# A change to a kernel

A Trainium2 kernel in Tile for eight cores. Each change is traced through the code before it is run; then its result is given, and at the end why.

## The inputs

From the reference program:

~~~python
kernel_name = 'mk_adj_ffn_d1_adj_r2_12a894'
_drawn_inputs = setup_float32
def setup_float32(seed: int=0):
    np.random.seed(seed)
    _w = jnp.asarray
    def _rec_inputs():
        import jax
        import jax.numpy as jnp
        _gk = jax.random.key(0)
        x = -0.0005207 + 1.001 * jax.random.normal(jax.random.fold_in(_gk, 1), (4096, 128), jnp.float32)
        _a = jax.random.bernoulli(jax.random.fold_in(_gk, 2), 0.00195312, (4096, 4096))
        _af = _a.astype(jnp.float32)
        adj = _af
        return (x, adj)
    x, adj = _rec_inputs()
    def _L0_gnn_setup():
        import jax, jax.numpy as jnp
        import numpy as np
        N, M, D = (4096, 4096, 128)
        GAMMA = 0.1
        NEG = -9000000000000000.0
        XAVIER_GAIN = 1.414
        key = jax.random.key(0)
        k1, k2, k3, k4, k5 = jax.random.split(key, 5)
        input1 = jax.random.normal(k1, (N, D), dtype=jnp.float32)
        input2 = jax.random.normal(k2, (M, D), dtype=jnp.float32)
        adj = (jax.random.uniform(k3, (N, M)) < 0.004).astype(jnp.float32)
        std = XAVIER_GAIN * float(np.sqrt(2.0 / (D + 1)))
        a1 = jax.random.normal(k4, (D, 1), dtype=jnp.float32) * std
        a2 = jax.random.normal(k5, (D, 1), dtype=jnp.float32) * std
        return {'input1': input1, 'input2': input2, 'adj': adj, 'a1': a1, 'a2': a2}
    _L0_gnn_all = _L0_gnn_setup()
    _L0_gnn_in = {k: v for k, v in _L0_gnn_all.items() if k in ('input2', 'a1', 'a2')}
    del _L0_gnn_all
    def _L0_ffn_setup():
        import jax, jax.numpy as jnp
        import numpy as np
        IN_CH = 128
        OUT_CH = 128
        key = jax.random.key(0)
        kx, kw, kb = jax.random.split(key, 3)
        x = jax.random.normal(kx, (8, 2048, IN_CH), dtype=jnp.float32)
        bound = 1.0 / np.sqrt(IN_CH)
        weight = jax.random.uniform(kw, (OUT_CH, IN_CH), dtype=jnp.float32, minval=-bound, maxval=bound)
        bias = jax.random.uniform(kb, (OUT_CH,), dtype=jnp.float32, minval=-bound, maxval=bound)
        return {'x': x, 'weight': weight, 'bias': bias}
    _L0_ffn_all = _L0_ffn_setup()
    _L0_ffn_in = {k: v for k, v in _L0_ffn_all.items() if k in ('weight', 'bias')}
    del _L0_ffn_all
    return {'x': x, 'adj': adj, 'L0_gnn_input2': _L0_gnn_in['input2'], 'L0_gnn_a1': _L0_gnn_in['a1'], 'L0_gnn_a2': _L0_gnn_in['a2'], 'L0_ffn_weight': _L0_ffn_in['weight'], 'L0_ffn_bias': _L0_ffn_in['bias']}
def setup_float32(seed=0):
    import zlib
    import numpy as np
    out = dict(_drawn_inputs(seed))
    spreads = {}
    factors = {'L0_ffn_bias': 3.466}
    for name, (base, spread) in spreads.items():
        noise = np.random.default_rng([zlib.crc32(name.encode()), seed]).standard_normal(out[name].shape)
        drawn = base * np.exp(spread * noise) if base else spread * noise
        out[name] = jnp.asarray(drawn.astype(out[name].dtype))
    for name, factor in factors.items():
        out[name] = (out[name] * factor).astype(out[name].dtype)
    return out
def setup_inputs():
    return {k: jnp.asarray(v).astype(jnp.bfloat16) for k, v in setup_float32(0).items()}
~~~

## The kernel

This version passes the check below.

~~~python
import math
import concourse.bass as bass
import concourse.tile as tile
from concourse import mybir
from concourse.masks import make_identity
BF = mybir.dt.bfloat16
F32 = mybir.dt.float32
I32 = mybir.dt.int32
ALU = mybir.AluOpType
ACT = mybir.ActivationFunctionType
AX = mybir.AxisListType
ET = mybir.EngineType
PSUM = bass.MemoryType.PSUM
N_IT = 4
N_JT = 32
LOG_SCALE = 72.0 * math.log(2.0)
LN_EPS = 1e-5
T_LIMIT = 20.0
RHO_LIMIT = 2.0 ** 25
NEG_BIG = -3.0e38
N_J1 = 24
POOL_U = range(24, 32)
HALVES = ((0, 0), (0, 1), (0, 2), (1, 0), (1, 1), (1, 2), (2, 0), (2, 1), (2, 2), (3, 0), (3, 1), (3, 2))
def input_shard_spec():
    return {
        "x": (("core_a", "core_b", "hbm"), None),
        "adj": (("core_a", "core_b", "hbm"), None),
    }
def kernel(tc, ins, outs):
    nc = tc.nc
    x, adj, vin = ins["x"], ins["adj"], ins["L0_gnn_input2"]
    a1, a2, wf, bias = ins["L0_gnn_a1"], ins["L0_gnn_a2"], ins["L0_ffn_weight"], ins["L0_ffn_bias"]
    out = outs[0]
    with (
        tc.tile_pool(name="const", bufs=1) as cp,
        tc.tile_pool(name="big", bufs=1) as bp,
        tc.tile_pool(name="work", bufs=2) as wp,
        tc.tile_pool(name="dram", bufs=1, space=bass.MemoryType.DRAM) as dp,
        tc.tile_pool(name="tp", bufs=3, space=PSUM) as tpp,
        tc.tile_pool(name="acc", bufs=1, space=PSUM) as accp,
        tc.tile_pool(name="misc", bufs=1, space=PSUM) as mp,
        tc.manual_schedule(engines={ET.PE, ET.DVE, ET.Activation, ET.SP, ET.Pool}),
    ):
        nc.scalar.preload_act_table_set("natural_log_exp_and_others")
        xs = cp.tile([128, N_IT, 128], BF, name="xs")
        nc.sync.dma_start(out=xs[:], in_=x[:, :].rearrange("(t p) d -> p t d", p=128))
        a1s = cp.tile([128, 1], BF, name="a1s")
        a2s = cp.tile([128, 1], BF, name="a2s")
        nc.scalar.dma_start(out=a1s[:], in_=a1[:, :])
        nc.scalar.dma_start(out=a2s[:], in_=a2[:, :])
        ws = cp.tile([128, 128], BF, name="ws")
        nc.scalar.dma_start(out=ws[:], in_=wf[:, :])
        bs = cp.tile([1, 128], BF, name="bs")
        nc.scalar.dma_start(out=bs[:], in_=bias[:].rearrange("(a d) -> a d", a=1))
        vr = [bp.tile([128, 4, 256], BF, name=f"vr{g}") for g in range(4)]
        ar = {(it, g): bp.tile([128, 1024], BF, name=f"ar{it}_{g}") for it, g in HALVES}
        a2h = bp.tile([128, 16, 256], BF, name="a2h")
        def load_v(g):
            if g < 3:
                nc.sync.dma_start(out=vr[g][:], in_=vin[g * 1024:(g + 1) * 1024, :].rearrange("(c p q) d -> p c (q d)", p=128, q=2))
            else:
                src = vin[3072:4096, :].rearrange("(r m f q) d -> r f m (q d)", r=4, m=4, q=2)
                for r in range(4):
                    nc.sync.dma_start(out=vr[g][r * 32:(r + 1) * 32], in_=src[r])
        def load_a(it, g):
            nc.sync.dma_start(out=ar[it, g][:], in_=adj[it * 128:(it + 1) * 128, g * 1024:(g + 1) * 1024])
        def load_a2():
            src = adj[:, 3072:4096].rearrange("(c p) (r f) -> r p c f", p=32, r=4)
            for r in range(4):
                nc.sync.dma_start(out=a2h[r * 32:(r + 1) * 32], in_=src[r])
        load_v(0)
        load_a(0, 0)
        load_v(1)
        load_v(2)
        load_v(3)
        for it, g in HALVES[1:9]:
            load_a(it, g)
        load_a2()
        for it, g in HALVES[9:12]:
            load_a(it, g)
        ones = cp.tile([128, 512], BF, name="ones")
        nc.vector.memset(ones[:], 1.0)
        nls = cp.tile([128, 1], F32, name="nls")
        nc.vector.memset(nls[:], -LOG_SCALE)
        epsc = cp.tile([128, 1], F32, name="epsc")
        nc.vector.memset(epsc[:], LN_EPS)
        tiny = cp.tile([128, 1], F32, name="tiny")
        nc.vector.memset(tiny[:], 1e-30)
        ident = cp.tile([128, 128], BF, name="ident")
        make_identity(nc, ident[:])
        identf = cp.tile([128, 128], F32, name="identf")
        make_identity(nc, identf[:])
        va = []
        for g in range(4):
            vg = bp.tile([128, 8, 130], BF, name=f"va{g}")
            nc.gpsimd.memset(vg[:, :, 128:130], 1.0)
            va.append(vg)
        wm = accp.tile([128, 512], F32, name="wm", tag="acc2")
        for _ in range(7):
            nc.tensor.matmul(wm[:], lhsT=ones[:, 0:128], rhs=ones[:], start=True, stop=True)
        ea = cp.tile([128, N_JT], F32, name="ea")
        eb = cp.tile([128, N_JT], F32, name="eb")
        t_all = cp.tile([128, N_JT], F32, name="t_all")
        tps = mp.tile([128, N_JT], F32, name="tps", tag="m")
        vq = [vr[g][:].rearrange("p c (q d) -> p (c q) d", q=2) for g in range(4)]
        tvs, vTs = {}, {}
        def v_trans(g):
            tvs[g] = tpp.tile([128, 1024], BF, name="tv", tag="tp")
            for b in range(8):
                nc.tensor.transpose(tvs[g][:, b * 128:(b + 1) * 128], vq[g][:, b, :], ident[:])
        def v_evac(g, on_act):
            vTs[g] = wp.tile([128, 1024], BF, name="vT")
            if on_act:
                nc.scalar.activation(vTs[g][:], tvs[g][:], ACT.Copy)
            else:
                nc.vector.tensor_copy(out=vTs[g][:], in_=tvs[g][:])
        def v_dot(g):
            for b in range(8):
                jt = g * 8 + b
                nc.tensor.matmul(tps[:, jt:jt + 1], lhsT=vTs[g][:, b * 128:(b + 1) * 128], rhs=a2s[:],
                                 start=(jt == 0), stop=(b == 7), skip_group_check=True)
        def v_exp(h):
            hs = slice(h * 16, (h + 1) * 16)
            nc.scalar.activation(ea[:, hs], tps[:, hs], ACT.Exp, bias=nls[:])
            nc.scalar.activation(eb[:, hs], tps[:, hs], ACT.Exp, bias=nls[:], scale=0.2)
        def v_aug(g):
            nc.gpsimd.tensor_copy(out=va[g][:, :, 0:128], in_=vq[g])
        aT = [bp.tile([128, N_J1, 128], BF, name=f"aT{it}") for it in range(N_IT)]
        aTx = bp.tile([128, N_JT - N_J1, 512], BF, name="aTx")
        tpa, accs = {}, {}
        def a_trans(k):
            src = ar[HALVES[k]][:].rearrange("p (c k q) -> p c q k", c=4, q=2)
            tpa[k] = tpp.tile([128, 1024], BF, name="tpa", tag="tp")
            for b in range(8):
                nc.tensor.transpose(tpa[k][:, b * 128:(b + 1) * 128], src[:, b // 2, b % 2, :], ident[:])
        def a_evac(k):
            it, g = HALVES[k]
            nc.scalar.activation(aT[it][:, g * 8:(g + 1) * 8, :].rearrange("p a b -> p (a b)"), tpa[k][:], ACT.Copy)
        def a_trans2():
            for b in range(8):
                m, q = b // 2, b % 2
                nc.vector.transpose(out=aTx[:, b, :], in_=a2h[:, :, 64 * m + q:64 * m + 64:2])
        def product(it, jts, lhs, reg, first, last):
            if it not in accs:
                accs[it] = accp.tile([128, 512], F32, name=f"acc{it}", tag=f"acc{it}")
            for jt in jts:
                nc.tensor.matmul(accs[it][:, reg * 256:reg * 256 + 129], lhsT=lhs(jt),
                                 rhs=va[jt // 8][:, jt % 8, 0:129],
                                 start=(first and jt == 0), stop=(last and jt == N_JT - 1), skip_group_check=True)
        def agg(k):
            it, g = HALVES[k]
            product(it, range(g * 8, g * 8 + 8), lambda jt: aT[it][:, jt, :], 0, True, True)
        def agg2(it):
            product(it, range(N_J1, N_JT), lambda jt: aTx[:, jt - N_J1, it * 128:(it + 1) * 128], 0, True, True)
        a1r = cp.tile([128, 128], BF, name="a1r")
        a1f = cp.tile([128, 1], F32, name="a1f")
        st = cp.tile([128, N_IT, 6], F32, name="st")
        mv = cp.tile([128, N_IT, 2], F32, name="mv")
        rs = cp.tile([128, N_IT], F32, name="rs")
        xn = cp.tile([128, N_IT, 128], BF, name="xn")
        xT = cp.tile([128, 512], BF, name="xT")
        rho = cp.tile([128, 512], BF, name="rho")
        chk = cp.tile([128, 2], F32, name="chk")
        s_bc = cp.tile([128, 512], F32, name="s_bc")
        xmb = cp.tile([128, N_IT, 128], F32, name="xmb")
        x0 = cp.tile([128, N_IT, 128], F32, name="x0")
        us = (bp.tile([128, N_J1, 512], BF, name="u1"), bp.tile([128, N_JT - N_J1, 512], BF, name="u2"))
        def u(jt):
            return us[jt // N_J1][:, jt % N_J1, :]
        def upper(jts):
            for jt in jts:
                eng = nc.gpsimd if jt in POOL_U else nc.vector
                eng.tensor_scalar(out=u(jt), in0=rho[:], scalar1=ea[:, jt:jt + 1], scalar2=eb[:, jt:jt + 1],
                                  op0=ALU.mult, op1=ALU.max)
        for t in range(N_IT):
            nc.vector.bn_stats(out=st[:, t, :], in_=xs[:, t, :])
        for t in range(N_IT):
            nc.vector.bn_aggr(out=mv[:, t, :], in_=st[:, t, :])
        nc.scalar.activation(rs[:], mv[:, :, 1], ACT.Ln, bias=epsc[:])
        nc.scalar.activation(rs[:], rs[:], ACT.Exp, scale=-0.5)
        nc.vector.tensor_copy(out=a1f[:], in_=a1s[:])
        nc.vector.tensor_scalar(out=a1r[:], in0=ones[:, 0:128], scalar1=a1f[:], scalar2=None, op0=ALU.mult)
        v_trans(0)
        v_evac(0, False)
        a_trans(0)
        a_evac(0)
        v_trans(1)
        v_dot(0)
        for g in range(4):
            v_aug(g)
        for t in range(N_IT):
            nc.vector.tensor_scalar(out=xn[:, t, :], in0=xs[:, t, :], scalar1=mv[:, t, 0:1], scalar2=rs[:, t:t + 1],
                                    op0=ALU.subtract, op1=ALU.mult)
        tx = tpp.tile([128, 1024], BF, name="tx", tag="tp")
        for t in range(N_IT):
            nc.tensor.transpose(tx[:, t * 128:(t + 1) * 128], xn[:, t, :], ident[:])
        nc.vector.tensor_copy(out=xT[:], in_=tx[:, 0:512])
        v_evac(1, False)
        v_trans(2)
        sp = accp.tile([128, 512], F32, name="sp", tag="acc3")
        nc.tensor.matmul(sp[:], lhsT=a1r[:], rhs=xT[:], start=True, stop=True)
        nc.scalar.activation(rho[:], sp[:], ACT.Exp, scale=0.8, accum_out=chk[:, 0:1])
        agg(0)
        v_dot(1)
        v_exp(0)
        v_evac(2, False)
        a_trans(1)
        a_evac(1)
        v_trans(3)
        v_dot(2)
        wst = cp.tile([128, 8], F32, name="wst")
        wc = cp.tile([128, 128], BF, name="wc")
        nc.vector.bn_stats(out=wst[:, 0:6], in_=ws[:])
        nc.vector.bn_aggr(out=wst[:, 6:8], in_=wst[:, 0:6])
        nc.vector.tensor_scalar(out=wc[:], in0=ws[:], scalar1=wst[:, 6:7], scalar2=None, op0=ALU.subtract)
        upper(range(0, 2))
        v_evac(3, False)
        a_trans(2)
        a_evac(2)
        v_dot(3)
        v_exp(1)
        nc.scalar.activation(t_all[:], tps[:], ACT.Copy)
        agg(1)
        upper(POOL_U)
        upper(range(2, 12))
        okc = cp.tile([128, 2], BF, name="okc")
        flag = cp.tile([1, 1], I32, name="flag")
        nc.vector.tensor_reduce(out=chk[:, 1:2], in_=t_all[:], axis=AX.X, op=ALU.max, apply_absolute_value=True)
        nc.vector.tensor_scalar(out=okc[:, 0:1], in0=chk[:, 1:2], scalar1=T_LIMIT, scalar2=None, op0=ALU.is_le)
        nc.vector.scalar_tensor_tensor(out=okc[:, 1:2], in0=chk[:, 0:1], scalar=RHO_LIMIT, in1=okc[:, 0:1],
                                       op0=ALU.is_le, op1=ALU.mult)
        upper(range(12, N_J1))
        wT = cp.tile([128, 128], BF, name="wT")
        bb = cp.tile([128, 128], F32, name="bb")
        misc = None
        n_h = len(HALVES)
        for k in range(3, n_h):
            a_trans(k)
            agg(k - 1)
            a_evac(k)
            if k == 8:
                nc.scalar.activation(s_bc[:], sp[:], ACT.Copy)
                misc = mp.tile([128, 512], F32, name="misc", tag="m")
                nc.tensor.matmul(misc[0:1, 0:1], lhsT=okc[:, 1:2], rhs=ones[:, 0:1], start=True, stop=False,
                                 skip_group_check=True)
                nc.tensor.matmul(misc[:, 128:256], lhsT=ones[0:1, 0:128], rhs=bs[:], start=False, stop=True,
                                 skip_group_check=True)
                nc.scalar.activation(bb[:], misc[:, 128:256], ACT.Copy)
                nc.vector.tensor_scalar(out=flag[:], in0=misc[0:1, 0:1], scalar1=127.5, scalar2=None, op0=ALU.is_lt)
        tw = tpp.tile([128, 1024], BF, name="tw", tag="tp")
        nc.tensor.transpose(tw[:, 0:128], wc[:], ident[:])
        nc.scalar.activation(wT[:], tw[:, 0:128], ACT.Copy)
        agg(n_h - 1)
        a_trans2()
        for it in range(N_IT):
            agg2(it)
        unsafe = nc.values_load(flag[0:1, 0:1], engines=[ET.DVE, ET.SP, ET.Activation], min_val=0, max_val=1)
        with tc.If(unsafe > 0):
            t_dram = dp.tile([4096], F32, name="t_dram")
            m_dram = dp.tile([512], F32, name="m_dram")
            with tc.tile_pool(name="slow", bufs=1) as fp:
                nc.sync.dma_start(out=t_dram[0:3072].rearrange("(c p q) -> p c q", p=128, q=2),
                                  in_=t_all[:, 0:N_J1].rearrange("p (c q) -> p c q", q=2))
                for r in range(4):
                    nc.sync.dma_start(
                        out=t_dram[3072 + 256 * r:3328 + 256 * r].rearrange("(m f q) -> f m q", m=4, q=2),
                        in_=t_all[r * 32:(r + 1) * 32, N_J1:N_JT].rearrange("p (m q) -> p m q", q=2))
                t_bc = fp.tile([128, 1024], F32, name="t_bc")
                rows = fp.tile([128, 1024], BF, name="rows")
                pen = fp.tile([128, 1024], F32, name="pen")
                mt = fp.tile([128, N_IT, 4], F32, name="mt")
                for g in range(4):
                    gs = slice(g * 1024, (g + 1) * 1024)
                    nc.sync.dma_start(out=t_bc[:], in_=t_dram[gs].rearrange("(a n) -> a n", a=1).broadcast_to([128, 1024]))
                    for it in range(N_IT):
                        nc.sync.dma_start(out=rows[:], in_=adj[it * 128:(it + 1) * 128, gs])
                        nc.vector.tensor_scalar(out=pen[:], in0=rows[:], scalar1=0.0, scalar2=NEG_BIG,
                                                op0=ALU.is_le, op1=ALU.mult)
                        nc.vector.tensor_tensor(out=pen[:], in0=pen[:], in1=t_bc[:], op=ALU.add)
                        nc.vector.tensor_reduce(out=mt[:, it, g:g + 1], in_=pen[:], axis=AX.X, op=ALU.max)
                mt2 = fp.tile([128, N_IT], F32, name="mt2")
                nc.vector.tensor_reduce(out=mt2[:], in_=mt[:], axis=AX.X, op=ALU.max)
                nc.sync.dma_start(out=m_dram[:].rearrange("(t p) -> p t", p=128), in_=mt2[:])
                m = fp.tile([128, 512], F32, name="m")
                nc.sync.dma_start(out=m[:], in_=m_dram[:].rearrange("(a n) -> a n", a=1).broadcast_to([128, 512]))
                nc.vector.tensor_tensor(out=m[:], in0=m[:], in1=s_bc[:], op=ALU.add)
                nc.vector.scalar_tensor_tensor(out=m[:], in0=m[:], scalar=0.2, in1=m[:], op0=ALU.mult, op1=ALU.max)
                for jt in range(N_JT):
                    z = fp.tile([128, 512], F32, name="z")
                    nc.vector.tensor_scalar(out=z[:], in0=s_bc[:], scalar1=t_all[:, jt:jt + 1], scalar2=None, op0=ALU.add)
                    nc.vector.scalar_tensor_tensor(out=z[:], in0=z[:], scalar=0.2, in1=z[:], op0=ALU.mult, op1=ALU.max)
                    nc.vector.tensor_tensor(out=z[:], in0=z[:], in1=m[:], op=ALU.subtract)
                    nc.vector.tensor_scalar(out=z[:], in0=z[:], scalar1=0.0, scalar2=-200.0, op0=ALU.min, op1=ALU.max)
                    nc.scalar.activation(u(jt), z[:], ACT.Exp, bias=nls[:])
        ys, qs = [], []
        for it in range(N_IT):
            qs.append(wp.tile([128, 2], F32, name="q", bufs=4))
            ys.append(wp.tile([128, 128], F32, name="y", bufs=4))
            nc.scalar.activation(ys[it][:], accs[it][:, 0:128], ACT.Copy, scale=0.9)
            nc.scalar.activation(qs[it][:, 0:1], accs[it][:, 128:129], ACT.Ln, scale=0.1, bias=tiny[:])
            nc.scalar.activation(qs[it][:, 0:1], qs[it][:, 0:1], ACT.Exp, scale=-1.0)
        for it in range(N_IT):
            nc.gpsimd.tensor_scalar(out=x0[:, it, :], in0=xs[:, it, :], scalar1=mv[:, it, 0:1], scalar2=None,
                                    op0=ALU.subtract)
            nc.gpsimd.tensor_tensor(out=ys[it][:], in0=ys[it][:], in1=x0[:, it, :], op=ALU.add)
            nc.gpsimd.tensor_scalar(out=xmb[:, it, :], in0=bb[:], scalar1=mv[:, it, 0:1], scalar2=None, op0=ALU.add)
        mine = bp.tile([128, N_IT, 128], BF, name="mine")
        every = bp.tile([128, N_IT, 1024], BF, name="every")
        w = [bp.tile([128, N_JT, 128], BF, name=f"w{it}") for it in range(N_IT)]
        def weights(it):
            nc.vector.tensor_tensor(out=w[it][:, 0:N_J1, :], in0=aT[it][:], in1=us[0][:, :, it * 128:(it + 1) * 128],
                                    op=ALU.min)
        def weights2(it):
            cs = slice(it * 128, (it + 1) * 128)
            nc.vector.tensor_tensor(out=w[it][:, N_J1:, :], in0=aTx[:, :, cs], in1=us[1][:, :, cs], op=ALU.min)
        def att(it, jts):
            product(it, jts, lambda jt: w[it][:, jt, :], 1, False, True)
        J1, J2 = range(N_J1), range(N_J1, N_JT)
        zs, fs, rss, svs, zTs = {}, {}, {}, {}, {}
        incs = []
        def epi_z(it):
            num, den = accs[it][:, 256:384], accs[it][:, 384:385]
            q = qs[it]
            nc.vector.tensor_scalar(out=q[:, 1:2], in0=den, scalar1=2.0 ** -110, scalar2=q[:, 0:1],
                                    op0=ALU.max, op1=ALU.mult)
            nc.vector.reciprocal(out=q[:, 1:2], in_=q[:, 1:2])
            z = zs[it] = wp.tile([128, 128], F32, name="z")
            nc.vector.scalar_tensor_tensor(out=z[:], in0=num, scalar=q[:, 1:2], in1=ys[it][:], op0=ALU.mult, op1=ALU.add)
            sv = svs[it] = wp.tile([128, 8], F32, name="sv")
            nc.vector.bn_stats(out=sv[:, 0:6], in_=z[:])
            nc.vector.bn_aggr(out=sv[:, 6:8], in_=sv[:, 0:6])
            nc.gpsimd.tensor_tensor(out=xmb[:, it, :], in0=z[:], in1=xmb[:, it, :], op=ALU.add)
        def epi_t(it):
            t = tpp.tile([128, 512], F32, name="zT", tag="tp")
            nc.tensor.transpose(t[:, 0:128], zs[it][:], identf[:])
            zT = zTs[it] = wp.tile([128, 128], BF, name="zTs")
            nc.scalar.activation(zT[:], t[:, 0:128], ACT.Copy)
            r = rss[it] = wp.tile([128, 1], F32, name="rr")
            nc.scalar.activation(r[:], svs[it][:, 7:8], ACT.Ln, bias=epsc[:])
            nc.scalar.activation(r[:], r[:], ACT.Exp, scale=-0.5)
        def epi_f(it):
            f = fs[it] = mp.tile([128, 512], F32, name="f", tag="m")
            nc.tensor.matmul(f[:, 0:128], lhsT=zTs[it][:], rhs=wT[:], start=True, stop=True)
        with tc.collective(replica_groups=[list(range(8))], shared_outs=[every[:]], sems=N_IT) as cc:
            def epi_o(it):
                nc.vector.scalar_tensor_tensor(out=mine[:, it, :], in0=fs[it][:, 0:128], scalar=rss[it][:],
                                               in1=xmb[:, it, :], op0=ALU.mult, op1=ALU.add)
                incs.append(cc.remote_dma_broadcast_einops(every[:, it], mine[:, it], remote_sem=cc.sems[it],
                                                           repeat="R (a b) f -> S (R a) (b f)", sizes={"a": 16, "b": 8}))
            weights(0)
            weights(1)
            weights2(0)
            weights(2)
            weights2(1)
            att(0, J1)
            att(1, J1)
            att(0, J2)
            epi_z(0)
            weights(3)
            att(2, J1)
            att(1, J2)
            epi_t(0)
            weights2(2)
            epi_z(1)
            weights2(3)
            att(3, J1)
            epi_f(0)
            epi_o(0)
            epi_t(1)
            att(2, J2)
            epi_z(2)
            epi_f(1)
            epi_o(1)
            att(3, J2)
            epi_t(2)
            epi_z(3)
            epi_f(2)
            epi_t(3)
            epi_o(2)
            epi_f(3)
            epi_o(3)
            for it in range(N_IT):
                cc.wait_inc(cc.sems[it], incs[it], acquire=[every[:, it]])
                nc.sync.dma_start(out=out[:, :].rearrange("(r t a b) d -> t r a (b d)", r=8, a=16, b=8)[it],
                                  in_=every[:, it])
~~~

## The check

Each version is built for the chip and then run in the instruction-level simulator with its race detector on. The run must end, and the outputs must be finite and agree with the reference within bounds. A version can fail by a data race, a semaphore race, a deadlock, NaN or inf, wrong values, a read of memory that it has not written, or a refusal by the build. The simulator fills memory that was never written with NaN and refuses most reads of bytes that still belong to an earlier tile. Tile gives a tile its slot at its first write; tiles of one tag take their slots in the order in which the code first writes them, while other ready work may be reordered; a deadlock over slots is found when the kernel is built.

## Change 1, to the kernel above

~~~diff
--- before.py
+++ after.py
@@ -19,8 +19,8 @@
 RHO_LIMIT = 2.0 ** 25
 NEG_BIG = -3.0e38
 N_J1 = 24
-POOL_U = range(24, 32)
-HALVES = ((0, 0), (0, 1), (0, 2), (1, 0), (1, 1), (1, 2), (2, 0), (2, 1), (2, 2), (3, 0), (3, 1), (3, 2))
+POOL_U = range(25, 32)
+HALVES = ((0, 0), (0, 1), (0, 2), (0, 3), (1, 0), (1, 1), (1, 2), (2, 0), (2, 1), (2, 2), (3, 0), (3, 1), (3, 2))
 def input_shard_spec():
     return {
         "x": (("core_a", "core_b", "hbm"), None),
@@ -51,21 +51,15 @@
         ws = cp.tile([128, 128], BF, name="ws")
         nc.scalar.dma_start(out=ws[:], in_=wf[:, :])
         bs = cp.tile([1, 128], BF, name="bs")
-        nc.scalar.dma_start(out=bs[:], in_=bias[:].rearrange("(a d) -> a d", a=1))
-        vr = [bp.tile([128, 4, 256], BF, name=f"vr{g}") for g in range(4)]
+        vr = [bp.tile([128, 8, 128], BF, name=f"vr{g}") for g in range(4)]
         ar = {(it, g): bp.tile([128, 1024], BF, name=f"ar{it}_{g}") for it, g in HALVES}
-        a2h = bp.tile([128, 16, 256], BF, name="a2h")
+        a2h = bp.tile([128, 12, 256], BF, name="a2h")
         def load_v(g):
-            if g < 3:
-                nc.sync.dma_start(out=vr[g][:], in_=vin[g * 1024:(g + 1) * 1024, :].rearrange("(c p q) d -> p c (q d)", p=128, q=2))
-            else:
-                src = vin[3072:4096, :].rearrange("(r m f q) d -> r f m (q d)", r=4, m=4, q=2)
-                for r in range(4):
-                    nc.sync.dma_start(out=vr[g][r * 32:(r + 1) * 32], in_=src[r])
+            nc.sync.dma_start(out=vr[g][:], in_=vin[g * 1024:(g + 1) * 1024, :].rearrange("(p b) d -> p b d", b=8))
         def load_a(it, g):
             nc.sync.dma_start(out=ar[it, g][:], in_=adj[it * 128:(it + 1) * 128, g * 1024:(g + 1) * 1024])
         def load_a2():
-            src = adj[:, 3072:4096].rearrange("(c p) (r f) -> r p c f", p=32, r=4)
+            src = adj[128:512, 3072:4096].rearrange("(c p) (r f) -> r p c f", p=32, r=4)
             for r in range(4):
                 nc.sync.dma_start(out=a2h[r * 32:(r + 1) * 32], in_=src[r])
         load_v(0)
@@ -73,11 +67,14 @@
         load_v(1)
         load_v(2)
         load_v(3)
-        for it, g in HALVES[1:9]:
+        for it, g in HALVES[1:10]:
             load_a(it, g)
         load_a2()
-        for it, g in HALVES[9:12]:
+        for it, g in HALVES[10:]:
             load_a(it, g)
+        nc.sync.dma_start(out=bs[:], in_=bias[:].rearrange("(a d) -> a d", a=1))
+        warm = cp.tile([128, 128], BF, name="warm")
+        nc.vector.memset(warm[:], 1.0)
         ones = cp.tile([128, 512], BF, name="ones")
         nc.vector.memset(ones[:], 1.0)
         nls = cp.tile([128, 1], F32, name="nls")
@@ -96,13 +93,13 @@
             nc.gpsimd.memset(vg[:, :, 128:130], 1.0)
             va.append(vg)
         wm = accp.tile([128, 512], F32, name="wm", tag="acc2")
-        for _ in range(7):
-            nc.tensor.matmul(wm[:], lhsT=ones[:, 0:128], rhs=ones[:], start=True, stop=True)
+        for _ in range(28):
+            nc.tensor.matmul(wm[:, 0:128], lhsT=warm[:], rhs=warm[:], start=True, stop=True)
         ea = cp.tile([128, N_JT], F32, name="ea")
         eb = cp.tile([128, N_JT], F32, name="eb")
         t_all = cp.tile([128, N_JT], F32, name="t_all")
         tps = mp.tile([128, N_JT], F32, name="tps", tag="m")
-        vq = [vr[g][:].rearrange("p c (q d) -> p (c q) d", q=2) for g in range(4)]
+        vq = [vr[g][:] for g in range(4)]
         tvs, vTs = {}, {}
         def v_trans(g):
             tvs[g] = tpp.tile([128, 1024], BF, name="tv", tag="tp")
@@ -125,21 +122,20 @@
             nc.scalar.activation(eb[:, hs], tps[:, hs], ACT.Exp, bias=nls[:], scale=0.2)
         def v_aug(g):
             nc.gpsimd.tensor_copy(out=va[g][:, :, 0:128], in_=vq[g])
-        aT = [bp.tile([128, N_J1, 128], BF, name=f"aT{it}") for it in range(N_IT)]
-        aTx = bp.tile([128, N_JT - N_J1, 512], BF, name="aTx")
+        aT = [bp.tile([128, N_J1 if it else N_JT, 128], BF, name=f"aT{it}") for it in range(N_IT)]
+        aTx = bp.tile([128, N_JT - N_J1, 384], BF, name="aTx")
         tpa, accs = {}, {}
         def a_trans(k):
-            src = ar[HALVES[k]][:].rearrange("p (c k q) -> p c q k", c=4, q=2)
+            src = ar[HALVES[k]][:].rearrange("p (k b) -> p b k", b=8)
             tpa[k] = tpp.tile([128, 1024], BF, name="tpa", tag="tp")
             for b in range(8):
-                nc.tensor.transpose(tpa[k][:, b * 128:(b + 1) * 128], src[:, b // 2, b % 2, :], ident[:])
+                nc.tensor.transpose(tpa[k][:, b * 128:(b + 1) * 128], src[:, b, :], ident[:])
         def a_evac(k):
             it, g = HALVES[k]
             nc.scalar.activation(aT[it][:, g * 8:(g + 1) * 8, :].rearrange("p a b -> p (a b)"), tpa[k][:], ACT.Copy)
         def a_trans2():
             for b in range(8):
-                m, q = b // 2, b % 2
-                nc.vector.transpose(out=aTx[:, b, :], in_=a2h[:, :, 64 * m + q:64 * m + 64:2])
+                nc.vector.transpose(out=aTx[:, b, :], in_=a2h[:, :, b::8])
         def product(it, jts, lhs, reg, first, last):
             if it not in accs:
                 accs[it] = accp.tile([128, 512], F32, name=f"acc{it}", tag=f"acc{it}")
@@ -151,7 +147,7 @@
             it, g = HALVES[k]
             product(it, range(g * 8, g * 8 + 8), lambda jt: aT[it][:, jt, :], 0, True, True)
         def agg2(it):
-            product(it, range(N_J1, N_JT), lambda jt: aTx[:, jt - N_J1, it * 128:(it + 1) * 128], 0, True, True)
+            product(it, range(N_J1, N_JT), lambda jt: aTx[:, jt - N_J1, it * 128 - 128:it * 128], 0, True, True)
         a1r = cp.tile([128, 128], BF, name="a1r")
         a1f = cp.tile([128, 1], F32, name="a1f")
         st = cp.tile([128, N_IT, 6], F32, name="st")
@@ -178,6 +174,10 @@
             nc.vector.bn_aggr(out=mv[:, t, :], in_=st[:, t, :])
         nc.scalar.activation(rs[:], mv[:, :, 1], ACT.Ln, bias=epsc[:])
         nc.scalar.activation(rs[:], rs[:], ACT.Exp, scale=-0.5)
+        wst = cp.tile([128, 1], F32, name="wst")
+        wc = cp.tile([128, 128], BF, name="wc")
+        nc.scalar.activation(wc[:], ws[:], ACT.Copy, scale=1.0 / 128.0, accum_out=wst[:])
+        nc.gpsimd.tensor_scalar(out=wc[:], in0=ws[:], scalar1=wst[:], scalar2=None, op0=ALU.subtract)
         nc.vector.tensor_copy(out=a1f[:], in_=a1s[:])
         nc.vector.tensor_scalar(out=a1r[:], in0=ones[:, 0:128], scalar1=a1f[:], scalar2=None, op0=ALU.mult)
         v_trans(0)
@@ -188,6 +188,9 @@
         v_dot(0)
         for g in range(4):
             v_aug(g)
+        for it in range(N_IT):
+            nc.gpsimd.tensor_scalar(out=x0[:, it, :], in0=xs[:, it, :], scalar1=mv[:, it, 0:1], scalar2=None,
+                                    op0=ALU.subtract)
         for t in range(N_IT):
             nc.vector.tensor_scalar(out=xn[:, t, :], in0=xs[:, t, :], scalar1=mv[:, t, 0:1], scalar2=rs[:, t:t + 1],
                                     op0=ALU.subtract, op1=ALU.mult)
@@ -208,11 +211,6 @@
         a_evac(1)
         v_trans(3)
         v_dot(2)
-        wst = cp.tile([128, 8], F32, name="wst")
-        wc = cp.tile([128, 128], BF, name="wc")
-        nc.vector.bn_stats(out=wst[:, 0:6], in_=ws[:])
-        nc.vector.bn_aggr(out=wst[:, 6:8], in_=wst[:, 0:6])
-        nc.vector.tensor_scalar(out=wc[:], in0=ws[:], scalar1=wst[:, 6:7], scalar2=None, op0=ALU.subtract)
         upper(range(0, 2))
         v_evac(3, False)
         a_trans(2)
@@ -238,7 +236,7 @@
             a_trans(k)
             agg(k - 1)
             a_evac(k)
-            if k == 8:
+            if k == 6:
                 nc.scalar.activation(s_bc[:], sp[:], ACT.Copy)
                 misc = mp.tile([128, 512], F32, name="misc", tag="m")
                 nc.tensor.matmul(misc[0:1, 0:1], lhsT=okc[:, 1:2], rhs=ones[:, 0:1], start=True, stop=False,
@@ -246,25 +244,18 @@
                 nc.tensor.matmul(misc[:, 128:256], lhsT=ones[0:1, 0:128], rhs=bs[:], start=False, stop=True,
                                  skip_group_check=True)
                 nc.scalar.activation(bb[:], misc[:, 128:256], ACT.Copy)
+                tw = tpp.tile([128, 1024], BF, name="tw", tag="tp")
+                nc.tensor.transpose(tw[:, 0:128], wc[:], ident[:])
+                nc.scalar.activation(wT[:], tw[:, 0:128], ACT.Copy)
                 nc.vector.tensor_scalar(out=flag[:], in0=misc[0:1, 0:1], scalar1=127.5, scalar2=None, op0=ALU.is_lt)
-        tw = tpp.tile([128, 1024], BF, name="tw", tag="tp")
-        nc.tensor.transpose(tw[:, 0:128], wc[:], ident[:])
-        nc.scalar.activation(wT[:], tw[:, 0:128], ACT.Copy)
         agg(n_h - 1)
-        a_trans2()
-        for it in range(N_IT):
-            agg2(it)
         unsafe = nc.values_load(flag[0:1, 0:1], engines=[ET.DVE, ET.SP, ET.Activation], min_val=0, max_val=1)
         with tc.If(unsafe > 0):
             t_dram = dp.tile([4096], F32, name="t_dram")
             m_dram = dp.tile([512], F32, name="m_dram")
             with tc.tile_pool(name="slow", bufs=1) as fp:
-                nc.sync.dma_start(out=t_dram[0:3072].rearrange("(c p q) -> p c q", p=128, q=2),
-                                  in_=t_all[:, 0:N_J1].rearrange("p (c q) -> p c q", q=2))
-                for r in range(4):
-                    nc.sync.dma_start(
-                        out=t_dram[3072 + 256 * r:3328 + 256 * r].rearrange("(m f q) -> f m q", m=4, q=2),
-                        in_=t_all[r * 32:(r + 1) * 32, N_J1:N_JT].rearrange("p (m q) -> p m q", q=2))
+                nc.sync.dma_start(out=t_dram[:].rearrange("(g p b) -> p g b", p=128, b=8),
+                                  in_=t_all[:].rearrange("p (g b) -> p g b", b=8))
                 t_bc = fp.tile([128, 1024], F32, name="t_bc")
                 rows = fp.tile([128, 1024], BF, name="rows")
                 pen = fp.tile([128, 1024], F32, name="pen")
@@ -292,27 +283,23 @@
                     nc.vector.tensor_tensor(out=z[:], in0=z[:], in1=m[:], op=ALU.subtract)
                     nc.vector.tensor_scalar(out=z[:], in0=z[:], scalar1=0.0, scalar2=-200.0, op0=ALU.min, op1=ALU.max)
                     nc.scalar.activation(u(jt), z[:], ACT.Exp, bias=nls[:])
-        ys, qs = [], []
-        for it in range(N_IT):
-            qs.append(wp.tile([128, 2], F32, name="q", bufs=4))
-            ys.append(wp.tile([128, 128], F32, name="y", bufs=4))
+        ys, qs = {}, {}
+        def epi_y(it):
+            qs[it] = wp.tile([128, 2], F32, name="q", bufs=4)
+            ys[it] = wp.tile([128, 128], F32, name="y", bufs=4)
             nc.scalar.activation(ys[it][:], accs[it][:, 0:128], ACT.Copy, scale=0.9)
             nc.scalar.activation(qs[it][:, 0:1], accs[it][:, 128:129], ACT.Ln, scale=0.1, bias=tiny[:])
             nc.scalar.activation(qs[it][:, 0:1], qs[it][:, 0:1], ACT.Exp, scale=-1.0)
-        for it in range(N_IT):
-            nc.gpsimd.tensor_scalar(out=x0[:, it, :], in0=xs[:, it, :], scalar1=mv[:, it, 0:1], scalar2=None,
-                                    op0=ALU.subtract)
             nc.gpsimd.tensor_tensor(out=ys[it][:], in0=ys[it][:], in1=x0[:, it, :], op=ALU.add)
-            nc.gpsimd.tensor_scalar(out=xmb[:, it, :], in0=bb[:], scalar1=mv[:, it, 0:1], scalar2=None, op0=ALU.add)
         mine = bp.tile([128, N_IT, 128], BF, name="mine")
         every = bp.tile([128, N_IT, 1024], BF, name="every")
         w = [bp.tile([128, N_JT, 128], BF, name=f"w{it}") for it in range(N_IT)]
         def weights(it):
-            nc.vector.tensor_tensor(out=w[it][:, 0:N_J1, :], in0=aT[it][:], in1=us[0][:, :, it * 128:(it + 1) * 128],
-                                    op=ALU.min)
+            nc.vector.tensor_tensor(out=w[it][:, 0:N_J1, :], in0=aT[it][:, 0:N_J1, :],
+                                    in1=us[0][:, :, it * 128:(it + 1) * 128], op=ALU.min)
         def weights2(it):
-            cs = slice(it * 128, (it + 1) * 128)
-            nc.vector.tensor_tensor(out=w[it][:, N_J1:, :], in0=aTx[:, :, cs], in1=us[1][:, :, cs], op=ALU.min)
+            a = aT[0][:, N_J1:, :] if it == 0 else aTx[:, :, it * 128 - 128:it * 128]
+            nc.vector.tensor_tensor(out=w[it][:, N_J1:, :], in0=a, in1=us[1][:, :, it * 128:(it + 1) * 128], op=ALU.min)
         def att(it, jts):
             product(it, jts, lambda jt: w[it][:, jt, :], 1, False, True)
         J1, J2 = range(N_J1), range(N_J1, N_JT)
@@ -347,36 +334,46 @@
                                                in1=xmb[:, it, :], op0=ALU.mult, op1=ALU.add)
                 incs.append(cc.remote_dma_broadcast_einops(every[:, it], mine[:, it], remote_sem=cc.sems[it],
                                                            repeat="R (a b) f -> S (R a) (b f)", sizes={"a": 16, "b": 8}))
+            epi_y(0)
+            for it in range(N_IT):
+                nc.gpsimd.tensor_scalar(out=xmb[:, it, :], in0=bb[:], scalar1=mv[:, it, 0:1], scalar2=None, op0=ALU.add)
             weights(0)
             weights(1)
+            a_trans2()
+            weights(2)
             weights2(0)
-            weights(2)
             weights2(1)
+            weights(3)
             att(0, J1)
+            agg2(1)
+            epi_y(1)
             att(1, J1)
+            agg2(2)
+            agg2(3)
+            epi_y(2)
+            epi_y(3)
             att(0, J2)
             epi_z(0)
-            weights(3)
-            att(2, J1)
+            weights2(2)
             att(1, J2)
             epi_t(0)
-            weights2(2)
             epi_z(1)
             weights2(3)
-            att(3, J1)
+            att(2, J1)
             epi_f(0)
             epi_o(0)
             epi_t(1)
             att(2, J2)
-            epi_z(2)
             epi_f(1)
             epi_o(1)
+            epi_z(2)
+            att(3, J1)
+            epi_t(2)
             att(3, J2)
-            epi_t(2)
+            epi_f(2)
+            epi_o(2)
             epi_z(3)
-            epi_f(2)
             epi_t(3)
-            epi_o(2)
             epi_f(3)
             epi_o(3)
             for it in range(N_IT):
~~~

### Trace

1. The diff, hunk by hunk.
- `POOL_U` becomes `range(25, 32)`. `HALVES` gains `(0, 3)`, so 13 entries.
- `vr` becomes `[128, 8, 128]` loaded as `(p b) d`; `a2h` shrinks to 12 row blocks from `adj[128:512]`.
- The loads are sliced `[1:10]` and `[10:]`; the `bs` load moves to the sync queue; `warm` is new and `wm` gets 28 narrow matmuls.
- `aT[0]` has 32 column tiles, `aTx` has 384 columns; `a_trans`, `a_trans2` and `agg2` are re-indexed.
- `wst`/`wc` move to ACT and Pool; `x0` is computed earlier on Pool.
- The block at `k == 8` moves to `k == 6` and takes `tw` (tag `tp`) with it.
- `a_trans2` and `agg2` move into the collective block; the `t_dram` write is one DMA.
- `epi_y` replaces the `ys`/`qs` loop; `weights`, `weights2` and the final order change.

2. The column permutation. `vr[g][p, b]` holds row `1024g + 8p + b`. `a_trans` views columns as `p (k b) -> p b k`, so block `b` transposes columns `8k + b` onto partition `k`. For `b = 0, 3, 7`, partition 5 holds columns 40, 43, 47, the same rows as `vr`. Values and adjacency agree for groups 0 to 2, and for `(0, 3)` too.

3. Does the DVE transpose agree in group 3? `a2h[32r + p, c, f]` is `adj[128 + 32c + p, 3072 + 256r + f]`. `a2h[:, :, b::8]` has 32 entries in `f` for every `b` (last, `b = 7`: 7 to 255). Transposing 32×32 blocks puts column `3072 + 256r + 8i + b` on partition `32r + i`, which is `3072 + 8(32r + i) + b`. The output column is `32c + p`, so core row 128 is column 0, matching `it * 128 - 128` for `it = 1`. Twelve blocks give 384 columns. The layouts agree.

4. Load slices: `HALVES[1:10]` is nine entries and `HALVES[10:]` is `(3,0), (3,1), (3,2)`. With entry 0 all 13 `ar` tiles are written.

5. Does every `u(jt)` still have a writer, now that `POOL_U` lost 24? `upper` is called with `range(0, 2)`, `POOL_U`, `range(2, 12)` and `range(12, N_J1)`. `N_J1` is still 24. The calls cover 0–1, 25–31, 2–11 and 12–23. Number 24 is in none of them. The hunk headers leave no room for an unseen edit: the offset is -2 after the hunk at old line 208 and still -2 at old line 238, with the `upper` calls unchanged between them.

6. Where is `u(24)`? `us[24 // 24][:, 0, :]` is the first 512 columns of tile `u2`, 1 KiB per partition. The other writer of `u(jt)` is in `tc.If(unsafe > 0)`, where `for jt in range(N_JT)` fills all 32. Could that branch be taken and supply it? `flag` is 1 only if the sum of `okc` over 128 partitions is below 127.5. `okc` needs the largest |t| at most 20 and the sum of exp(0.8 s) at most 2^25. With `a1`, `a2` of standard deviation 1.414·sqrt(2/129) = 0.176 over 128 terms, their norms are about 2; t over 4096 standard-normal rows stays near 8. `x` is normalised, so s is about as wide; 512 terms of exp(0.8 s) stay far below 3.3e7. The branch is not entered.

7. Who reads it? `weights2(0)` takes `us[1][:, :, 0:128]`, all eight slots, slot 0 included. `in1` therefore contains 128 bytes-pairs per partition that nothing has written. `bp` has `bufs=1` and `u2` has its own name, so no former tile supplies contents. `weights2(1)`, `(2)` and `(3)` read the rest of that slot. The result goes to `w[it][:, 24, :]` and, through `att(it, J2)`, into `accs[it][:, 256:385]`. Never-written SBUF is NaN in the simulator. Tile orders the read after the Pool writes of slots 1–7 but cannot make a missing write.

8. PSUM tags. `tp` has 3 slots, `acc0`–`acc3` and `m` one each: 8 banks. `tw` is first written after `tpa[6]` and before `tpa[7]`; it reuses the slot of `tpa[4]`, whose reader `a_evac(4)` stands earlier on ACT. `s_bc` reads `sp` at `k == 6`, and `acc3` is first written by `agg(10)` at `k = 11`. `acc2` follows `wm` at `k = 8`. `misc` needs `okc`, which DVE makes before its later `upper` work and with no wait on PE's loop. No cycle appears.

9. Accumulation flags. `start` is true only at `jt == 0` in region 0 of each accumulator, issued first in that bank. The Trainium skill's PSUM page says such a matmul clears bits over the whole bank, so region 1's first matmul at columns 256–384 overwrites. `agg2` begins at `jt = 24` without `start` and adds to region 0, and `epi_y(it)` follows it on ACT for `it = 1..3`. For `it = 0`, `agg(3)` supplies group 3 before `epi_y(0)`.

10. `wc` and `wst`. ACT writes `wc` and the sum of `ws/128` into `wst`; Pool then subtracts that mean and rewrites `wc` from `ws`. All operands are SBUF, legal for Pool. `x0` reads `xs` and `mv`, both written, and `ys` is added to it after `epi_y` wrote it.

11. Epilogue slots. `z` and `sv` have two slots: `epi_z(2)` needs `epi_t(0)`, and `epi_z(3)` needs `epi_t(1)`, both earlier. Tag `m` alternates `epi_f`/`epi_o` from 0 to 3. `rr` of `epi_t(2)` needs `epi_o(0)`, earlier. These orders have no cycle.

12. Space: `ar` grows 2 KiB and `aT` 2 KiB, `a2h` and `aTx` shrink 2 KiB each. The other additions are small.

13. Weighing. One fault was found, and it is certain on every schedule: slot 0 of `u2` has no writer on the path taken, yet `weights2(0)` reads it. It is expected to show first as a read of never-written memory. No build refusal, race or deadlock was found ahead of it.

Verdict before the run: it reads memory that it has not written, or goes out of bounds (chance of passing: 3 in 100).

### Result

The version read memory that it had not written, or went out of bounds.

~~~text
concourse.bass_interp.WorkerFailure: Worker process crashed during simulation: 1 (exit code 1), 2 (exit code 1), 3 (exit code 1), 4 (exit code 1), 5 (exit code 1), 6 (exit code 1), 7 (exit code 1), 8 (exit code 1)
Worker 1 raised RuntimeError: Attempt to read data for sbuf tensor u2_245 (id: 61) accessed memory that's partially uninitialized
(The other workers' errors are in this exception's `raised`, and on stderr.)
~~~

## Trying a fix

Steps 5 to 7 already found it: "u2_245", "partially uninitialized", is `u2`, whose slot 0, `u(24)`, has no writer before `weights2(0)` reads it. `POOL_U` dropped 24; extending the last `upper` call supplies it from DVE and keeps the seven-tile Pool share.

~~~diff
--- before.py
+++ after.py
@@ -228,5 +228,5 @@
         nc.vector.scalar_tensor_tensor(out=okc[:, 1:2], in0=chk[:, 0:1], scalar=RHO_LIMIT, in1=okc[:, 0:1],
                                        op0=ALU.is_le, op1=ALU.mult)
-        upper(range(12, N_J1))
+        upper(range(12, POOL_U.start))
         wT = cp.tile([128, 128], BF, name="wT")
         bb = cp.tile([128, 128], F32, name="bb")
~~~

The four `upper` calls now cover 0–1, 25–31, 2–11 and 12–24, so all 32 slots have exactly one writer. `ea` and `eb` column 24 exist after `v_exp(1)`, and `okc` still precedes the added instruction on DVE. No tile or slot is added. What remains is a fault that the stopped run hid, in the moved epilogue or the transposed layout; steps 8 to 11 leave little room for one. Chance of passing: 91 in 100.

The patched version passed the check.

The run confirms that writing tile 24 was all this check still lacked; it was not run on a chip. The patch cures the fault: DVE now writes the missing data, and Pool keeps its seven tiles, so no part of the change is given up. The forecast's "all 32 slots have exactly one writer" holds for the four calls only; the `tc.If` body also writes them. No other printed place needs mending.

## Why change 1 failed

The deciding rule comes from the check's text: memory must be written before it is read. Before the change, `POOL_U` began at 24, exactly where `upper(range(12, N_J1))` stopped, so the calls covered all tiles. A chip (not run) would be harmed: leftover bytes would enter the `ALU.min`, then the attention sums for 128 columns of `adj`.

The trace in hindsight. The forecast was right, and by the real cause. Step 5 decided it by listing the four `upper` ranges; steps 6 and 7 followed the gap to its tile and readers. Step 6 rested on an estimate of the inputs to say the `If` body is skipped; the result supports it, since that body would have written every `u(jt)`. The patched version keeps the layouts, slot order and accumulation flags of steps 2, 3, 8 and 9, so those doubts are settled for the simulator only. The trace named no second fault, and the patched run showed none.

To carry over. When a constant that splits tiles between engines moves, list every range that the writing calls cover and check that their union is all tiles; here another range ended at a different constant that had merely been equal.
